# A change to a kernel

A Trainium2 kernel in raw Bass. Each change is traced through the code before it is run; then its result is given, and at the end why.

## The inputs

The reference program's inputs, by name, type and shape:

~~~text
L0_attn_x: float32 [1, 4096, 256]
L0_attn_rms_w: float32 [256]
L0_attn_W_in: float32 [256, 1024]
L0_attn_conv_w: float32 [512, 1, 4]
L0_attn_conv_b: float32 [512]
L0_attn_W_x: float32 [512, 544]
L0_attn_W_dt: float32 [512, 512]
L0_attn_A_log: float32 [512, 16]
L0_attn_W_out: float32 [512, 256]
L0_ffn_w1: float32 [8, 256, 704]
L0_ffn_w3: float32 [8, 256, 704]
L0_ffn_w2: float32 [8, 704, 256]
~~~

## The kernel

This version passes the check below. Parts that the changes do not touch are left out, as marked.

~~~python
import concourse.bass as bass
from concourse import mybir
from contextlib import ExitStack
f32 = mybir.dt.float32
bf16 = mybir.dt.bfloat16
ALU = mybir.AluOpType
ACT = mybir.ActivationFunctionType
def mamba_moe_layer(nc, x, rms_w, W_in, conv_w, conv_b, W_x, W_dt, A_log, W_out, w1, w3, w2, out):
    T, D = x.shape[1], x.shape[2]
    DI, N = A_log.shape
    TAPS = conv_w.shape[2]
    E, _, FF = w1.shape
    P = 128
    TC = T // E
    NT = TC // P
    KD = D // P
    ND = DI // P
    HALO = TAPS - 1
    NG = 2
    GPD = N // NG
    Q = ND * GPD
    NS = Q * NG
    RING = 4
    HC = 4
    LAG = 3
    AHEAD = 3
    SG = 4
# ... lines 28 to 36 stand in the diff
    SN = 2 * NG
    LAG_E = 2
    SWITCH = 24
    FT = FF // P
    FR = FF - FT * P
    W = 2 * N
    assert FR * 2 == P and Q % RING == 0 and Q % HC == 0 and TC == 512 and GPD * NG == N and N % SG == 0
    EPS = 1e-5
    ctx = ExitStack()
    with ctx:
        def sb(name, shape, dt=f32):
            return ctx.enter_context(nc.sbuf_tensor(name, shape, dt))
        def pb(name):
            return ctx.enter_context(nc.psum_tensor(name, [P, TC], f32))
        def sem(name):
            return ctx.enter_context(nc.semaphore(name))
        b_all = sb("b_all", [P, N, TC])
        c_all = sb("c_all", [P, N, TC])
        ring = sb("ring", [P, RING, NG, TC])
        hc = sb("hc", [P, HC, NG, TC])
        dt_ = sb("dt_", [P, ND, TC])
        xs = sb("xs", [P, ND, TC])
        u = sb("u", [P, ND, TC])
        yt = sb("yt", [P, TC])
        sres = [sb(f"sres{b}", [P, ND, TC]) for b in range(2)]
        xin = sb("xin", [P, NT, D])
        xT = sb("xT", [P, KD, TC])
        xpre = sb("xpre", [P, ND, HALO + TC])
        hb = sb("hb", [P, FT + 1, TC])
        x1 = sb("x1", [P, NT, D])
        xn2 = xin
        bc_s = hb[0:W, FT, :]
        w_a = sb("w_a", [P, KD * 2 * DI])
        wbc = sb("wbc", [P, ND, W])
        wout = sb("wout", [P, ND, D])
        cdiag = sb("cdiag", [P, ND, TAPS - 1, P])
        w13 = sb("w13", [P, KD, 2, FT * P])
        w13t = sb("w13t", [P, KD, P])
        w2s = sb("w2s", [P, FT + 1, D])
        ident = sb("ident", [P, P])
        a_neg = sb("a_neg", [P, ND, N])
        cw = sb("cw", [P, ND, TAPS])
        cb = sb("cb", [P, ND])
        rw = sb("rw", [P, KD])
        state = sb("state", [P, Q, NG])
        bn = sb("bn", [P, NT, 6])
        mv = sb("mv", [P, NT, 2])
        bn2 = sb("bn2", [P, NT, 6])
        mv2 = sb("mv2", [P, NT, 2])
        st = sb("st", [P, 3, 8, NT])
        st2 = sb("st2", [P, 4, NT])
        consts = sb("consts", [P, 2, NT])
        taken = sb("taken", [1, 1])
        win = w_a[:, :].rearrange("p (k n) -> p k n", k=KD)
        wc = w_a[:, :].rearrange("p (k n) -> p k n", k=ND)
        wc_kept = nc.dram_tensor("wc_kept", [P, ND * DI], f32, kind="Internal")
        bc_kept = nc.dram_tensor("bc_kept", [W, TC], f32, kind="Internal")
        wx_ld = hb[:, :, :].rearrange("p a b -> p (a b)")[:, 0:ND * (DI + W)].rearrange("p (k n) -> p k n", k=ND)
        wxT = w13[:, :, :, :].rearrange("p k j f -> p (k j f)")[:, 0:ND * DI].rearrange("p (k n) -> p k n", k=ND)
        wc_first = hb[:, 0:ND, :]
        wdt_ld = sres[1][:, :, :]
        ubank = pb("ubank")
        ybank = pb("ybank")
        ebank = [pb("ebank0"), pb("ebank1")]
        gbank = [pb(f"gbank{b}") for b in range(4)]
        NB = len(gbank)
        PLAN = [
            (0, "front", "IN", 0, 2.4), (0, "front", "IN", 1, 1.7), (1, "front", "IN", 2, 2.4), (2, "front", "IN", 3, 2.5),
            (2, "front", "CV", 0, 4.2), (2, "front", "CV", 1, 5.2), (3, "back", "YT", 3, 5.4), (4, "front", "CV", 2, 6.2),
            (5, "back", "M", 0, 9.8), (5, "front", "CV", 3, 6.7), (5, "back", "M", 1, 9.6), (10, "front", "RES", 0, 11.2),
            (10, "front", "RES", 1, 11.4), (10, "front", "RES", 2, 12.2), (11, "front", "RES", 3, 12.4),
            (12, "scan", "YT", 0, 14.4), (12, "front", "BC", 0, 13.7), (14, "back", "OXT", 0, 14.9), (15, "front", "DT", 0, 19.3),
            (15, "back", "GATE", 0, 18.2), (16, "back", "GATE", 1, 17.4), (17, "back", "GATE", 2, 17.7),
            (17, "back", "GATE", 3, 18.4), (18, "back", "GATE", 4, 19.2), (18, "back", "TAIL", 0, 23.5),
            (18, "back", "UP", 0, 20.3), (20, "scan", "YT", 1, 22.0), (21, "back", "UP", 1, 22.2), (21, "back", "UP", 2, 22.4),
            (21, "back", "UP", 3, 23.2), (21, "back", "UP", 4, 23.4), (22, "front", "DT", 1, 27.2), (23, "front", "DT", 2, 25.8),
            (23, "back", "DOWN", 0, 29.2), (27, "back", "DOWN", 1, 32.3), (28, "front", "DT", 3, 33.4),
            (29, "scan", "YT", 2, 31.4), (31, "next", "XT", 0, 31.6)]
# ... lines 115 to 119 left out
        FIRST = [
# ... lines 121 to 125 left out
            (16, "front", "RES", 0, 21.4), (16, "front", "RES", 1, 19.7), (18, "scan", "YT", 0, 19.2),
            (18, "front", "RES", 2, 20.9), (18, "front", "RES", 3, 21.2), (19, "front", "BC", 0, 23.4),
            (20, "front", "DT", 0, 23.5), (21, "scan", "YT", 1, 23.2), (25, "front", "DT", 1, 29.2), (26, "front", "DT", 2, 26.5),
            (27, "front", "DT", 3, 32.4), (29, "scan", "YT", 2, 31.4), (31, "next", "XT", 0, 31.5)]
        FINAL = [
            (3, "back", "YT", 3, 4.4), (4, "back", "M", 0, 8.9), (4, "back", "M", 1, 8.7), (10, "back", "OXT", 0, 10.9),
            (11, "back", "GATE", 0, 13.2), (12, "scan", "YT", 0, 12.9), (12, "back", "GATE", 1, 13.4), (13, "back", "GATE", 2, 14.2),
            (13, "back", "GATE", 3, 14.4), (14, "back", "GATE", 4, 15.2), (14, "back", "TAIL", 0, 16.9), (14, "back", "UP", 0, 16.3),
            (16, "back", "UP", 1, 16.6), (17, "back", "UP", 2, 17.3), (17, "back", "UP", 3, 17.6), (18, "back", "UP", 4, 18.4), (18, "scan", "YT", 1, 19.4),
            (19, "back", "DOWN", 0, 22.9), (20, "back", "DOWN", 1, 23.9), (21, "ahead", "M", 0, 28.9),
            (23, "ahead", "YH", 0, 24.4), (25, "ahead", "YH", 1, 26.2), (26, "ahead", "M", 1, 40.0), (28, "ahead", "OXH", 0, 28.6),
            (28, "ahead", "GT", 0, 29.6), (29, "ahead", "GT", 1, 30.5), (30, "ahead", "YH", 2, 30.9), (30, "ahead", "GT", 2, 31.4),
            (31, "ahead", "UH", 0, 31.9), (31, "ahead", "UH", 1, 34.2)]
        LAST = [
            (0, "back", "UH", 2, 3.2), (2, "back", "YH", 3, 2.9), (4, "back", "DN", 0, 9.0), (6, "back", "OXH", 1, 7.0),
            (7, "back", "DN", 1, 9.2), (8, "back", "GT", 5, 9.6), (8, "back", "UH", 5, 9.8), (9, "back", "GT", 3, 10.2),
            (10, "back", "UH", 3, 11.0), (11, "back", "GT", 4, 11.5), (12, "back", "UH", 4, 12.8), (13, "back", "DN", 2, 14.0),
            (14, "back", "DN", 3, 15.0)]
        BANKS = {"XT": KD, "OXT": KD}
        WHOLE = ("IN", "CV", "RES", "DT", "GATE", "UP", "TAIL", "YT", "XT", "OXT", "M", "DOWN", "OXH")
        PLACE, made, used = {}, [0] * NB, [""] * NB
        out_at = [-100.0] * NB
        def here(part, i):
            if part in ("late", "late x"):
                return i == 0, -1
            if i == -1:
                return (part in ("front", "next"), -1 if part == "front" else -2)
            if part == "ahead":
                return i == E - 1, E
            return {"scan": 0 <= i < E, "back": i >= 1, "front": 0 <= i < E - 1, "next": 0 <= i < E - 2}[part], i
        def plan(i):
            return SETUP if i == -1 else FIRST if i == 0 else LAST if i == E else FINAL if i == E - 1 else PLAN
        for i in range(-1, E + 1):
            added = {k: until for _, _, name, k, until in plan(i) if name == "CV"}
            for at, part, name, k, until in plan(i):
                on, of = here(part, i)
                if name == "CV":
                    continue
                for j in range(BANKS.get(name, 1) if on else 0):
                    b = min(range(NB), key=lambda b: out_at[b])
                    made[b] += 1
                    assert name not in ("M", "DOWN") or used[b] in WHOLE
                    used[b] = name
                    PLACE[of, name, k * BANKS.get(name, 1) + j] = b, made[b]
                    out_at[b] = i * Q + until
                    if name == "IN" and i >= 0:
                        made[b] += 1
                        PLACE[of, "CV", k] = b, made[b]
                        out_at[b] = i * Q + added[k]
        full = [sem(f"full{b}") for b in range(NB)]
        free = [sem(f"free{b}") for b in range(NB)]
        def has_front(i):
            return -1 <= i < E - 1
        def has_scan(i):
            return 0 <= i < E
        def has_back(i):
            return i >= 1
        def has_next(i):
            return i < E - 2
        def wait_full(e, i, name, k):
            b, n = PLACE[i, name, k]
            e.wait_ge(full[b], n)
            return gbank[b]
        def wait_read(e, i, name, k):
            b, n = PLACE[i, name, k]
            e.wait_ge(free[b], n)
        def wait_free(e, i, name, k):
            b, n = PLACE[i, name, k]
            if n > 1:
                e.wait_ge(free[b], n - 1)
            return gbank[b]
        def wait_dt(e, c, d):
            wait_read(e, c - 1, "DT", d)
        def filled(ins, i, name, k):
            ins.then_inc(full[PLACE[i, name, k][0]], 1)
# ... lines 201 to 213 stand in the diff
                ins.then_inc(self.sem, 1)
        x_in, x1_in, w13_in, w2_in, stored, win_in, wc_in, bc_out = (Event(n, k) for n, k in (
            ("x_in", 16), ("x1_in", 16), ("w13_in", 64), ("w2_in", 32), ("stored", 16), ("win_in", 16), ("wc_in", 16), ("bc_out", 16)))
        b_in = [Event(f"b_in{g}", 16) for g in range(N // SG)]
        c_in = [Event(f"c_in{g}", 16) for g in range(N // SG)]
        bn_ok = Event("bn_ok", 1)
        stats = Event("stats", 1)
        roots = Event("roots", 5)
        scales = Event("scales", 1)
        xn_ok = Event("xn_ok", NT)
        halo_ok = Event("halo_ok", 1)
        xs_ok = Event("xs_ok", ND)
        soft = Event("soft", 3 * ND)
# ... lines 227 to 234 stand in the diff
        ch_ok = Event("ch_ok", Q)
        y_ok = Event("y_ok", Q)
        yv_ok = Event("yv_ok", ND)
        x1a_ok = Event("x1a_ok", NT)
        bn2_ok = Event("bn2_ok", 1)
        stats2 = Event("stats2", 1)
        m_ok = Event("m_ok", NT // 2)
        pre_ok = Event("pre_ok", NT // 2)
        roots2 = Event("roots2", 3)
        scales2 = Event("scales2", 1)
        xn2_ok = Event("xn2_ok", NT)
        silu_ok = Event("silu_ok", 3)
# ... lines 247 to 255 stand in the diff
            else:
                bud_ok.wait(e, c, before(dve_bu(c), q) + 1)
        def wait_all_bu(e, c, q):
            bup_ok.wait(e, c, before(pool_bu(c), q))
            bud_ok.wait(e, c, before(dve_bu(c), q))
        def halved(c, q):
            return c == E - 1 and q >= QH
        def spot(c, q):
            if halved(c, q):
                m = q - QH
                return ND // 2 + m // (N // SN) % 2, m % (N // SN) * SN, SN, slice(m // GPD * HF, (m // GPD + 1) * HF)
            return q // GPD, q % GPD * NG, NG, slice(0, TC)
        def scans(c, q):
            return NG * q if not halved(c, q) else NG * QH + SN * (q - QH)
        def tile_of(buf, c, q):
            tile = buf[:, q % RING, :, :]
            return tile.rearrange("p a t -> p (a t)").rearrange("p (n t) -> p n t", n=SN) if halved(c, q) else tile
        def e_of(c, j):
            if c < E - 1 or j < NG * QH:
                return ebank[j % 2][:, :]
            return ebank[j // 2 % 2][:, j % 2 * HF:(j % 2 + 1) * HF]
        def tile_before(c, q, by):
            return (c, q - by) if q >= by else (c - 1, q - by + Q)
        s_small, s_wx_in, s_wdt_in, s_wout_in = sem("s_small"), sem("s_wx_in"), sem("s_wdt_in"), sem("s_wout_in")
        s_id, s_rwl, s_tap = sem("s_id"), sem("s_rwl"), sem("s_tap")
        s_cd = sem("s_cd")
        s_an = sem("s_an")
        s_wk = sem("s_wk")
        s_cw_in = sem("s_cw_in")
        s_wb = sem("s_wb")
        s_wx = sem("s_wx")
        s_tr = sem("s_tr")
        s_pr = sem("s_pr")
        s_wc = sem("s_wc")
        s_cv = sem("s_cv")
        s_hc = sem("s_hc")
        s_hd = sem("s_hd")
        s_si = sem("s_si")
        s_bnh, s_sth, s_rth, s_sch, s_xnh = ([sem(f"s_{n}{h}") for h in range(2)] for n in ("bnh", "sth", "rth", "sch", "xnh"))
        all_states = state[:, :, :].rearrange("p q n -> p (q n)")
        staged = w_a[:, 0:2 * HF].rearrange("p (f t) -> p f t", f=2)
        staged_tail = w_a[FR:P, 2 * HF:3 * HF]
        def summed(c):
            return xin if c == E - 1 else x1
        def normed(c):
            return x1 if c == E - 1 else xn2
        POOL_CONSTS = 10
        spare = (ubank, ybank, *ebank)
        FED = 2
        block = ctx.enter_context(nc.Block())
        def rows(t, c):
            return t[0, bass.ds(c * TC, TC), :].rearrange("(b p) d -> p b d", p=P)
        def run(table, table0, final, last, group, always=False):
            for i in range(E + 1):
                on = {"next": (has_next(i), i + 2, i), "front": (has_front(i), i + 1, i),
                      "late": (i == 0, 0, -1), "late x": (i == 0, 1, -1), "scan": (has_scan(i), i, i), "back": (has_back(i), i - 1, i),
                      "ahead": (i == E - 1, i, E)}
                for q in range(Q):
                    if always or has_scan(i):
                        group(i, q)
                    for at, part, job in (table0 if i == 0 else last if i == E else final if i == E - 1 else table):
                        if at == q and on[part][0]:
                            job(on[part][1], on[part][2])
        @block.sync
        def _(e):
            def load_x(c):
                e.dma_start(xin[:, :, :], rows(x, c)).then_inc(x_in.sem, 16)
            def load_x1(c):
                e.dma_start(summed(c)[:, :, :], rows(x, c)).then_inc(x1_in.sem, 16)
# ... lines 325 to 340 left out
            def load_b(c, g):
                wait_all_bu(e, c - 1, Q - GPD + SQ * (g + 1))
# ... lines 343 to 345 left out
            def load_c(c, g):
                ch_ok.wait(e, c - 1, Q - GPD + SQ * (g + 1))
# ... lines 348 to 366 left out
            def iteration(i):
                if 0 < i < E:
# ... lines 369 to 386 left out
                if has_back(i) and i < E:
                    if i == E - 1:
# ... lines 389 to 410 left out
                if has_back(i) and i < E - 1:
                    stored.wait(e, i - 1)
                    load_x1(i)
            for i in range(E):
                iteration(i)
            for b in range(NT):
                wait_read(e, E, "DN", b)
                e.dma_start(rows(out, E - 1)[:, b:b + 1, :], summed(E - 1)[:, b:b + 1, :]).then_inc(stored.sem, 16)
            e.wait_ge(stored.sem, (E - 1) * 16 + NT * 16)
        @block.gpsimd
        def _(e):
# ... lines 422 to 451 left out
            def bu(c, q):
# ... lines 453 to 456 left out
                if c == 0 and before(POOL_BU_0, q) == before(POOL_BU_0, FED):
                    bup_ok.wait(e, 0, before(POOL_BU_0, FED))
# ... lines 459 to 461 left out
                bup_ok.by(e.tensor_tensor(tile_of(ring, c, q), b_all[:, n:n + many, tok],
                                          u[:, d, tok].unsqueeze(1).broadcast_to([P, many, tok.stop - tok.start]), ALU.mult))
            def group(c, q):
                d, n, many, tok = spot(c, q)
                if (c, q) == (E - 1, Q - 1):
# ... lines 467 to 473 left out
                if r < Q and r in pool_bu(c):
                    bu(c, r)
                elif r >= Q and has_scan(c + 1) and r - Q in pool_bu(c + 1):
                    bu(c + 1, r - Q)
# ... lines 478 to 483 left out
            for q in range(FED, AHEAD):
                if q in POOL_BU_0:
                    bu(0, q)
            table = [(4, "scan", u_of(ND - 1)), (10, "back", back), (21, "next", front), (24, "front", u_of(0)),
# ... lines 488 to 490 left out
            run(table, table0, [(4, "scan", u_of(ND - 1))], [], group)
        @block.vector
        def _(e):
# ... lines 494 to 522 left out
                    last = e.scalar_tensor_tensor(xs[:, d, back:TC], bank[:, 0:TC - back], cw[:, d, k:k + 1], xs[:, d, back:TC],
                                                  ALU.mult, ALU.add)
                    if k > 0:
                        last.then_inc(s_cv, 1)
                        e.wait_ge(s_cv, (TAPS - 2) * d + back)
                read_out(e.tensor_copy(xpre[:, d, 0:HALO], bank[:, TC - HALO:TC]), -1, "IN", d)
            def first_u():
                wait_dt(e, 0, 0)
                u_ok.by(e.tensor_tensor(u[:, 0, :], dt_[:, 0, :], xs[:, 0, :], ALU.mult))
            def feed(q, n):
                u_ok.wait(e, 0, 1)
                bank = wait_full(e, -1, "SEL", q * NG + n)
                read_out(e.tensor_tensor(ring[:, q, n, :], bank[:, :], u[:, 0, :], ALU.mult), -1, "SEL", q * NG + n)
            def fed(c, i):
                for n in range(NG):
                    feed(1, n)
                bud_ok.by(take())
                bud_ok.wait(e, 0, 1)
                bup_ok.by(take())
            def take():
                return e.tensor_copy(taken[:, :], ident[0:1, 0:1])
            def row_stats(c, src, tmp, dst, first, second):
                for b in range(NT):
                    last = e.bn_stats(tmp[:, b, :], src[:, b, :])
                first.by(last)
                first.wait(e, c)
                take()
                for b in range(NT):
                    last = e.bn_aggr(dst[:, b, :], tmp[:, b, :])
                second.by(last)
            def x_stats(c, i):
                x_in.wait(e, c)
                stats.wait(e, c - 1)
                roots.wait(e, c - 1)
                row_stats(c, xin, bn, mv, bn_ok, stats)
            def dt_of(d):
                def job(c, i):
                    soft.wait(e, c, 3 * (d + 1))
                    e_ok.wait(e, c - 1, GPD * NG * (d + 1))
                    u_ok.wait(e, c - 1, d + 1)
                    bank = wait_full(e, i, "DT", d)
                    read_out(e.scalar_tensor_tensor(dt_[:, d, :], bank[:, :], 0.0, xpre[:, d, HALO:HALO + TC], ALU.max, ALU.add), i, "DT", d)
                return job
            def bu(c, q):
                d, n, many, tok = spot(c, q)
                ub_ok.wait(e, c, (ND // 2 + tok.start // HF if halved(c, q) else d) + 1)
                if d == 0 or (c, d) == (0, 1):
                    b_in[n // SG].wait(e, c)
                cb, qb = tile_before(c, q, RING)
                ch_ok.wait(e, cb, qb + 1)
                st_ok.wait(e, cb, qb // 2 + 1)
                ub = ubank[:, (d - ND // 2) * HF:(d - ND // 2 + 1) * HF] if halved(c, q) else ubank[:, :]
                bud_ok.by(e.tensor_tensor(tile_of(ring, c, q), b_all[:, n:n + many, tok],
                                          ub.unsqueeze(1).broadcast_to([P, many, tok.stop - tok.start]), ALU.mult))
            def group(c, q):
                if c > 0 or q >= FED:
                    wait_bu(e, c, q)
                d, n0, many, tok = spot(c, q)
                if tok.start == 0:
                    st_ok.wait(e, c - 1, (d * N + n0) // (2 * NG) + 1)
                else:
                    st_ok.wait(e, c, (q - GPD) // 2 + 1)
                for n in range(many):
                    j = scans(c, q) + n
                    if c == 0 and q == 0:
                        feed(q, n)
                    if c == 0 and q < FED:
                        wait_read(e, -1, "SEL", j)
                    e_ok.wait(e, c, j + 2 - j % 2 if halved(c, q) else j + 1)
                    row = tile_of(ring, c, q)[:, n, :]
# ... lines 593 to 602 stand in the diff
            def gated(d):
                def job(c, i):
                    bank = wait_full(e, i, "YT", d)
                    sr_ok.wait(e, c)
                    mine = sres[c % 2][:, d, :]
                    read_out(e.tensor_tensor(mine, bank[:, :], mine, ALU.mult), i, "YT", d)
                return job
            def m_stats(c, i):
                stats2.wait(e, c - 1)
                scales2.wait(e, c - 1)
                for b in range(NT):
                    bank = wait_full(e, i, "M", b // 2)
                    last = e.bn_stats(bn2[:, b, :], bank[:, b % 2 * D:(b % 2 + 1) * D])
                bn2_ok.by(last)
                bn2_ok.wait(e, c)
                take()
                for b in range(NT):
                    last = e.bn_aggr(mv2[:, b, :], bn2[:, b, :])
                stats2.by(last)
            def last_c(c, i):
                q = Q - 1
                d, n, many, tok = spot(c, q)
                h_ok.wait(e, c, scans(c, q) + many)
                y_ok.wait(e, c, q + 1 - HC)
                e.tensor_tensor(tile_of(hc, c, q)[:, NG:, :], tile_of(ring, c, q)[:, NG:, :], c_all[:, n + NG:n + many, tok], ALU.mult).then_inc(s_hc, 1)
            def gated_half(g):
                def job(c, i):
                    bank = wait_full(e, i, "YH", g)
                    sr_ok.wait(e, c)
                    mine = sres[c % 2][:, ND // 2 + g % 2, g // 2 * HF:(g // 2 + 1) * HF]
                    read_out(e.tensor_tensor(mine, bank[:, 0:HF], mine, ALU.mult), i, "YH", g)
                return job
            def stats_half(h):
                def job(c, i):
                    bank = wait_full(e, i, "M", h)
                    for b in range(2):
                        last = e.bn_stats(bn2[:, 2 * h + b, :], bank[:, b * D:(b + 1) * D])
                    last.then_inc(s_bnh[h], 1)
                    e.wait_ge(s_bnh[h], 1)
                    take()
                    for b in (2 * h, 2 * h + 1):
                        last = e.bn_aggr(mv2[:, b, :], bn2[:, b, :])
                    last.then_inc(s_sth[h], 1)
                return job
            def ahead_hidden(c, i):
                e.wait_ge(s_si, 2)
                wait_read(e, i, "GT", 2)
                tail = hb[FR:P, FT, 0:HF]
                e.tensor_tensor(tail, tail, staged_tail, ALU.mult).then_inc(s_hd, 1)
                wait_read(e, i, "UH", 0)
                e.tensor_tensor(hb[:, 0:2, 0:HF], hb[:, 0:2, 0:HF], staged, ALU.mult).then_inc(s_hd, 1)
            def up_half(i, k, f, many, h):
                bank, mine = wait_full(e, i, "UH", k), hb[:, f:f + many, h * HF:(h + 1) * HF]
                read_out(e.tensor_tensor(mine, mine, bank[:, 0:many * HF].rearrange("p (f t) -> p f t", f=many), ALU.mult), i, "UH", k)
            def normal_last(c, i):
                e.wait_ge(s_rth[1], 3)
                e.tensor_tensor(st2[:, 3, 2:4], st2[:, 2, 2:4], st2[:, 1, 2:4], ALU.mult).then_inc(s_sch[1], 1)
                stored.wait(e, c - 1)
                e.wait_ge(s_sch[1], 1)
                bank = gbank[PLACE[i, "M", 1][0]]
                for b in range(2, NT):
                    e.tensor_scalar(normed(c)[:, b, :], bank[:, (b - 2) * D:(b - 1) * D], st2[:, 1, b:b + 1], st2[:, 3, b:b + 1],
                                    ALU.mult, ALU.add).then_inc(s_xnh[1], 1)
            def turned_last(c, i):
                bank = wait_full(e, i, "OXH", 1)
                read_out(e.tensor_copy(xT[:, :, HF:TC], bank[:, :].rearrange("p (k t) -> p k t", k=KD)), i, "OXH", 1)
            def add_rows(i, b):
                wait_read(e, i, "M", b // 2)
                bank, row = wait_full(e, i, "DN", b), summed(E - 1)[:, b, :]
                read_out(e.tensor_tensor(row, row, bank[:, 0:D], ALU.add), i, "DN", b)
# ... lines 673 to 706 left out
            table = [(4, "back", gated(ND - 1)), (8, "back", m_stats), (12, "scan", gated(0)), (17, "front", dt_of(0)),
                     (19, "next", x_stats), (19, "scan", gated(1)), (20, "back", hidden(0)), (20, "back", hidden(1)),
                     (20, "back", hidden_tail), (21, "back", hidden(2)), (22, "back", hidden(3)), (23, "back", hidden(4)),
                     (26, "front", dt_of(1)), (27, "front", dt_of(2)), (30, "scan", gated(2)),
                     (30, "front", dt_of(ND - 1))]
            table0 = [(0, "late", fed), (4, "late", dt_of(1)), (5, "late", dt_of(2)), (9, "late", dt_of(3)),
                      (19, "next", x_stats), (19, "scan", gated(0)), (23, "scan", gated(1)), (27, "front", dt_of(0)),
                      (27, "front", dt_of(1)), (29, "front", dt_of(2)), (30, "scan", gated(2)), (30, "front", dt_of(ND - 1))]
            final = [(4, "back", gated(ND - 1)), (7, "back", m_stats), (12, "scan", gated(0)), (16, "back", hidden(0)),
                     (16, "back", hidden(1)), (16, "back", hidden_tail), (17, "back", hidden(2)), (17, "back", hidden(3)),
                     (18, "back", hidden(4)), (19, "scan", gated(1)), (24, "ahead", gated_half(0)), (25, "ahead", gated_half(1)),
                     (26, "ahead", stats_half(0)), (30, "ahead", gated_half(2))]
# ... lines 719 to 723 left out
        def _(e):
# ... lines 725 to 731 left out
            def group(c, q):
                d, n0, many, tok = spot(c, q)
                wait_dt(e, c, d)
                for n in range(many):
                    j = scans(c, q) + n
                    h_ok.wait(e, c, j - 1 if not halved(c, q) or j == NG * QH else j - j % 2 - 2)
# ... lines 738 to 747 left out
                if c == E - 1 and q + 1 >= QH:
                    if (q + 1) % GPD == 0 and q + 1 < Q:
                        u_half(c, (q + 1 - QH) // GPD)
                elif q + 1 < Q and (q + 1) % GPD == 0:
                    u_bank(c, d + 1)
                elif q + 1 == Q and has_scan(c + 1):
                    u_bank(c + 1, 0)
            def u_half(c, h):
                u_ok.wait(e, c, ND)
                bud_ok.wait(e, c, before(dve_bu(c), QH + h * GPD))
                ub_ok.by(e.activation(ubank[:, :].rearrange("p (d t) -> p d t", d=ND // 2), u[:, ND // 2:ND, h * HF:(h + 1) * HF], ACT.Copy))
            def u_bank(c, d):
                u_ok.wait(e, c, d + 1)
                bud_ok.wait(e, c, before(dve_bu(c), d * GPD))
# ... lines 762 to 838 left out
            def y_read(d):
                def job(c, i):
                    y_ok.wait(e, c, GPD * (d + 1))
                    if d > 0:
                        wait_full(e, c, "YT", d - 1)
                    elif c > 0:
                        wait_full(e, c, "YT", ND - 1)
                    yv_ok.by(e.activation(yt[:, :], ybank[:, :], ACT.Copy))
                return job
# ... lines 848 to 866 left out
            def residual(*ts):
                def job(c, i):
                    x1_in.wait(e, c)
                    scales.wait(e, c)
                    for t in ts:
                        residual_rows(c, i, t)
                return job
# ... lines 874 to 879 left out
            def y_half(g):
                def job(c, i):
                    y_ok.wait(e, c, QH + N // SN * (g + 1))
                    if g < 2:
                        wait_full(e, c, "YT", 1)
                    else:
                        wait_full(e, i, "YH", g - 2)
                    two = slice(g % 2 * HF, (g % 2 + 1) * HF)
                    yv_ok.by(e.activation(yt[:, two], ybank[:, two], ACT.Copy))
                return job
# ... lines 890 to 913 left out
            def ahead_normal(c, i):
# ... lines 915 to 969 left out
            def down_on(t):
                def job(c, i):
                    xn2_ok.wait(e, c)
                    bank = wait_free(e, i, "DOWN", t)
                    pre_ok.by(e.activation(bank[:, :].rearrange("p (b d) -> p b d", b=2), x1[:, 2 * t:2 * t + 2, :], ACT.Copy))
                return job
            def down_out(t):
                def job(c, i):
                    pre_ok.wait(e, c, t + 1)
                    bank = wait_full(e, i, "DOWN", t)
                    read_out(e.activation(x1[:, 2 * t:2 * t + 2, :], bank[:, :].rearrange("p (b d) -> p b d", b=2), ACT.Copy), i, "DOWN", t)
                return job
            def gate(*fs):
                def job(c, i):
                    for f in fs:
                        move("GATE", f, i, hb[:, f, :])
                return job
            def tails(c, i):
                bank = wait_full(e, i, "TAIL", 0)
                silu_ok.by(e.activation(hb[FR:P, FT, :], bank[0:FR, :], ACT.Copy))
            def gate_silus(c, i):
                e.preload_act_table(ACT.Silu)
                wait_read(e, i, "GATE", FT - 1)
                silu_ok.by(e.activation(hb[:, 0:FT, :], hb[:, 0:FT, :], ACT.Silu))
                silu_ok.wait(e, c, 1)
                silu_ok.by(e.activation(hb[FR:P, FT, :], hb[FR:P, FT, :], ACT.Silu))
                if has_front(i):
                    res_silu(c + 2, i)
                e.preload_act_table_set(LOG_EXP)
            rooted(0, -2)
            scales.wait(e, 0)
            for b in range(NT // 2):
                xn_ok.by(e.activation(xin[:, b, :], xin[:, b, :], ACT.Identity, bias=st[:, 0, 3, b:b + 1], scale=st[:, 0, 4, b:b + 1]))
            e.wait_ge(s_rwl, 16)
            move("XT", 0, -2, xT[:, 0, :], rw[:, 0:1])
            def tap(d):
                bank = wait_full(e, -1, "IN", d)
                e.activation(xs[:, d, :], bank[:, :], ACT.Copy, scale=cw[:, d, HALO:TAPS]).then_inc(s_tap, 1)
            def silu_first(d):
                wait_read(e, -1, "IN", d)
                xs_ok.by(e.activation(xs[:, d, :], xs[:, d, :], ACT.Silu, bias=cb[:, d:d + 1]))
            e.wait_ge(s_cw_in, 16)
            tap(0)
            e.wait_ge(s_small, 32)
            e.activation(a_neg[:, :, :], a_neg[:, :, :], ACT.Exp).then_inc(s_an, 1)
            e.wait_ge(s_an, 1)
            e.activation(a_neg[:, :, :], a_neg[:, :, :], ACT.Copy, scale=-1.0).then_inc(s_an, 1)
            e.wait_ge(s_an, 2)
            e.preload_act_table(ACT.Silu)
            tap(1)
            e.wait_ge(s_tr, ND)
            e.activation(wxT[:, ND - 1, :], spare[ND - 1][:, :], ACT.Copy).then_inc(s_wx, 1)
            tap(2)
            silu_first(0)
            tap(3)
            silu_first(1)
            silu_first(2)
            e.wait_ge(s_wb, 1)
            e.wait_ge(s_pr, 1)
            e.activation(wc_first[:, :, 0:P], ubank[:, :].rearrange("p (k n) -> p k n", k=ND), ACT.Copy).then_inc(s_wc, 1)
            silu_first(3)
            e.preload_act_table_set(LOG_EXP)
            rooted(1, -1)
            softplus(0)(0, -1)
            bc_read(0, -1)
            table = [(0, "front", before_conv(0)), (1, "front", before_conv(1)), (2, "front", before_conv(2)), (2, "back", y_read(ND - 1)),
                     (3, "front", before_conv(3)), (3, "front", convolved(0)), (4, "front", convolved(1)), (5, "front", convolved(2)), (5, "back", residual(0, 1)),
                     (7, "front", convolved(3)), (8, "front", silus), (9, "back", rooted2), (9, "back", m_copy),
                     (10, "scan", y_read(0)), (11, "front", res(0, 1)), (12, "back", normal2), (13, "front", res(2, 3)),
                     (13, "front", bc_read), (14, "back", turned("OXT")), (16, "front", softplus(0)), (17, "back", gate(0, 1)),
                     (18, "back", gate(2, 3)), (18, "scan", y_read(1)), (19, "back", gate(4)), (19, "back", tails),
                     (20, "back", gate_silus), (22, "next", rooted), (24, "front", softplus(1)), (25, "front", softplus(2)),
                     (27, "scan", y_read(2)), (28, "next", normal_rows(0, 1)), (29, "next", normal_rows(2, 3)), (30, "front", softplus(ND - 1)),
                     (31, "next", turned("XT"))]
            table += [(24, "back", down_on(0)), (26, "back", down_on(1)), (29, "back", down_out(0)),
# ... lines 1045 to 1053 stand in the diff
            table0 = [(1, "late", wc_first_part), (2, "scan", first_u), (2, "late", wc_rest(1)), (4, "late", softplus(1)),
                      (4, "late", wc_rest(2)), (5, "late x", normal), (5, "late", softplus(2)), (7, "late", softplus(3)),
                      (10, "late", res(0, 1)), (11, "late", res(2, 3)), (11, "late x", turned("XT")), (13, "scan", y_read(0)),
                      (14, "front", before_conv(0, 1)), (16, "front", convolved(0)), (16, "front", before_conv(2, 3)),
                      (18, "front", convolved(1)), (18, "front", convolved(2)), (19, "front", convolved(3)),
                      (19, "front", silus_first), (20, "scan", y_read(1)), (20, "front", res(0, 1)), (22, "front", res(2, 3)),
                      (24, "front", bc_read), (25, "next", rooted), (25, "front", softplus(0)), (27, "front", softplus(1)),
                      (27, "scan", y_read(2)), (28, "next", normal), (29, "front", softplus(2)), (30, "front", softplus(ND - 1)),
                      (31, "next", turned("XT"))]
            run(table, table0, final, last, group)
        @block.tensor
        def _(e):
            def product(out_ap, terms):
                for n, (a, b) in enumerate(terms):
                    last = e.matmul(out_ap, a, b, start=(n == 0), stop=(n == len(terms) - 1))
                return last
            def cols(n):
                return slice(n * P, (n + 1) * P)
            def turn_block(bank, b, src):
                return e.matmul(bank[:, cols(b)], src, ident[:, :], is_transpose=True, start=(b == 0), stop=(b == NT - 1),
                                skip_group_check=True)
            def add_on(out_ap, terms):
                for n, (a, b) in enumerate(terms):
                    last = e.matmul(out_ap, a, b, start=False, stop=(n == len(terms) - 1), skip_group_check=True)
                return last
            def weights_x(*js):
                e.wait_ge(s_id, POOL_CONSTS)
                e.wait_ge(s_wx_in, 16)
                for j in js:
                    for k in range(ND):
                        last = e.transpose(spare[j][:, cols(k)], wx_ld[:, k, cols(j)], ident[:, :])
                    last.then_inc(s_tr, 1)
            def weights_c():
                e.wait_ge(s_wdt_in, 16)
                e.wait_ge(s_wx, ND)
                for k in range(ND):
                    last = product(ubank[:, cols(k)], [(wxT[:, j, cols(k)], wdt_ld[:, j, 0:P]) for j in range(ND)])
                last.then_inc(s_pr, 1)
            def weights_rest(h):
                def job(c, i):
                    bank = wait_free(e, -1, "WC", h)
                    ks, n = (range(ND), slice(P, 2 * P)) if h == 0 else (range(2 * h - 2, 2 * h), slice(2 * P, DI))
                    for j, k in enumerate(ks):
                        wide = n.stop - n.start
                        last = product(bank[:, j * wide:(j + 1) * wide], [(wxT[:, m, cols(k)], wdt_ld[:, m, n]) for m in range(ND)])
                    filled(last, -1, "WC", h)
                return job
            def spread(n):
                if n == 0:
                    wait_read(e, -1, "BC", 0)
                bank = wait_free(e, -1, "SEL", n)
                filled(e.matmul(bank[:, :], ident[:, n:n + 1].broadcast_to([P, P]), hb[:, FT, :], start=True, stop=True), -1, "SEL", n)
            def due(i, q):
                if i < E - 1 or (i == E - 1 and q < SWITCH):
                    return [tile_before(i, q, LAG)]
                if i == E:
                    return [(E - 1, Q - LAG_E + q)] if q < LAG_E else []
                return [(i, t) for t in range(q - (LAG if q == SWITCH else LAG_E), q - LAG_E + 1)]
            def group(i, q):
                for c, t in due(i, q):
                    if not has_scan(c):
                        continue
                    if halved(c, t):
                        summed_half(c, t)
                    else:
                        summed_whole(c, t)
            def summed_whole(c, q):
                d, k = q // GPD, q % GPD
                if k == 0:
                    yv_ok.wait(e, c, d)
# ... lines 1124 to 1130 left out
            def summed_half(c, q):
                g, k, many = (q - QH) // (N // SN), q % (N // SN), N // SN
# ... lines 1133 to 1135 left out
                for n in range(SN):
                    if (q, n) == (Q - 1, NG):
# ... lines 1138 to 1151 left out
            def y_half(g):
                def job(c, i):
                    yv_ok.wait(e, c, ND // 2 + g + 1)
                    bank = wait_free(e, i, "YH", g)
                    for b in range(2):
                        last = e.matmul(bank[:, cols(b)], yt[:, cols(g % 2 * 2 + b)], ident[:, :], is_transpose=True,
                                        start=(b == 0), stop=(b == 1), skip_group_check=True)
                    filled(last, i, "YH", g)
                return job
# ... lines 1161 to 1243 left out
            def project_in(name, d):
                def job(c, i):
                    if (name, d) == ("IN", 0):
                        if c == 0:
                            win_in.wait(e, c)
                        elif c > 1:
# ... lines 1250 to 1270 left out
            def dt_in(d):
                def job(c, i):
                    if c == 0:
# ... lines 1274 to 1277 left out
                        elif d > 1:
# ... lines 1279 to 1355 left out
            jobs.update({"YH": y_half, "OXH": turn_half, "GT": lambda j: expand_half("GT", j), "UH": lambda j: expand_half("UH", j),
# ... lines 1357 to 1362 left out
            final += [(20, "back", contract_on(0)), (22, "back", contract_on(1)), (22, "ahead", project_part(0, 0, 1)),
                      (25, "ahead", project_part(0, 2)), (25, "ahead", project_part(0, 3)), (26, "ahead", project_part(1, 0, 1)),
                      (31, "ahead", project_part(1, 2))]
# ... lines 1366 to 1390 left out
~~~

## The check

Each version is built for the chip and then run in the instruction-level simulator with its race detector on. The run must end, and the outputs must be finite and agree with the reference within bounds. A version can fail by a data race, a semaphore race, a deadlock, NaN or inf, wrong values, a read of memory that it has not written, or a refusal by the build. The simulator fills memory that was never written with NaN and refuses most reads of bytes that still belong to an earlier tile.

## Change 1, to the kernel above

~~~diff
--- before.py
+++ after.py
@@ -28,9 +28,11 @@
     SQ = SG // NG
     POOL_BU = (1, 4, 7, 10, 11, 14, 17, 18, 21, 22, 23, 24, 27, 29)
     DVE_BU = tuple(q for q in range(Q) if q not in POOL_BU)
+    POOL_BU_1 = tuple(q for q in POOL_BU if q != 10)
+    DVE_BU_1 = tuple(q for q in range(Q) if q not in POOL_BU_1)
     POOL_BU_0 = (1, 2, 6, 8, 12, 13, 18, 19, 22, 23, 28, 30)
     DVE_BU_0 = tuple(q for q in range(Q) if q not in POOL_BU_0)
-    POOL_BU_E = (1, 4, 7, 8, 10, 11, 14, 16, 19, 20, 21, 23, 25, 26, 29)
+    POOL_BU_E = (1, 4, 7, 8, 11, 14, 16, 19, 20, 21, 23, 25, 26, 29)
     DVE_BU_E = tuple(q for q in range(Q) if q not in POOL_BU_E)
     QH = Q // 2
     HF = TC // 2
@@ -201,13 +203,14 @@
         def read_out(ins, i, name, k):
             ins.then_inc(free[PLACE[i, name, k][0]], 1)
         class Event:
-            def __init__(self, name, number, in_first=None):
+            def __init__(self, name, number, in_first=None, in_second=None):
                 self.sem, self.number = sem("s_" + name), number
                 self.in_first = number if in_first is None else in_first
+                self.in_second = number if in_second is None else in_second
             def wait(self, e, c, j=None):
                 if j is None:
                     j = self.in_first if c == 0 else self.number
-                n = c * self.number + j + (self.in_first - self.number if c > 0 else 0)
+                n = c * self.number + j + (self.in_first - self.number if c > 0 else 0) + (self.in_second - self.number if c > 1 else 0)
                 if n > 0:
                     e.wait_ge(self.sem, n)
             def by(self, ins):
@@ -227,8 +230,8 @@
         u_ok = Event("u_ok", ND)
         ub_ok = Event("ub_ok", ND)
         sr_ok = Event("sr_ok", 1)
-        bud_ok = Event("bud_ok", len(DVE_BU), len(DVE_BU_0))
-        bup_ok = Event("bup_ok", len(POOL_BU), len(POOL_BU_0))
+        bud_ok = Event("bud_ok", len(DVE_BU), len(DVE_BU_0), len(DVE_BU_1))
+        bup_ok = Event("bup_ok", len(POOL_BU), len(POOL_BU_0), len(POOL_BU_1))
         e_ok = Event("e_ok", NS)
         h_ok = Event("h_ok", NS)
         st_ok = Event("st_ok", Q // 2)
@@ -247,9 +250,9 @@
         def before(tiles, q):
             return sum(t < q for t in tiles)
         def pool_bu(c):
-            return POOL_BU_0 if c == 0 else POOL_BU_E if c == E - 1 else POOL_BU
+            return POOL_BU_0 if c == 0 else POOL_BU_1 if c == 1 else POOL_BU_E if c == E - 1 else POOL_BU
         def dve_bu(c):
-            return DVE_BU_0 if c == 0 else DVE_BU_E if c == E - 1 else DVE_BU
+            return DVE_BU_0 if c == 0 else DVE_BU_1 if c == 1 else DVE_BU_E if c == E - 1 else DVE_BU
         def wait_bu(e, c, q):
             if q in pool_bu(c):
                 bup_ok.wait(e, c, before(pool_bu(c), q) + 1)
@@ -593,10 +596,10 @@
                     first = d * N + n0 + n
                     h_ok.by(e.tensor_tensor_scan(row, e_of(c, j), row, initial=all_states[:, first:first + 1],
                                                  op0=ALU.mult, op1=ALU.add))
-                if (c, q) == (E - 1, QH):
+                if (c, q) in ((1, 8), (E - 1, QH)):
                     bu(c, q + 1)
                     bu(c, q + 2)
-                elif q + 1 < Q and q + 1 in dve_bu(c) and (c, q) != (E - 1, QH + 1):
+                elif q + 1 < Q and q + 1 in dve_bu(c) and (c, q) not in ((1, 9), (E - 1, QH + 1)):
                     bu(c, q + 1)
                 elif q + 1 == Q and has_scan(c + 1):
                     bu(c + 1, 0)
@@ -1045,9 +1048,9 @@
                       (31, "back", down_out(1))]
             final = [(2, "back", y_read(ND - 1)), (4, "back", residual(0, 1)), (8, "back", rooted2), (8, "back", m_copy), (8, "back", scaled2), (9, "back", normal2),
                      (10, "scan", y_read(0)), (10, "back", turned("OXT")), (13, "back", gate(0, 1)), (14, "back", gate(2, 3)),
-                     (15, "back", gate(4)), (15, "back", tails), (16, "back", gate_silus), (16, "scan", y_read(1)), (19, "back", down_on(0)),
+                     (15, "back", gate(4)), (15, "back", tails), (16, "back", gate_silus), (17, "scan", y_read(1)), (18, "back", down_on(0)),
                      (20, "back", down_on(1)), (21, "ahead", residual(0)), (22, "back", down_out(0)), (23, "ahead", y_half(0)),
-                     (23, "back", down_out(1)), (25, "ahead", y_half(1)), (26, "ahead", residual(1)), (27, "ahead", ahead_normal),
+                     (24, "back", down_out(1)), (25, "ahead", y_half(1)), (26, "ahead", residual(1)), (27, "ahead", ahead_normal),
                      (28, "ahead", ahead_turned), (29, "ahead", y_half(2)), (29, "ahead", ahead_gates(0)),
                      (30, "ahead", ahead_gates(1)), (31, "ahead", ahead_gate_tail), (31, "ahead", ahead_up)]
             last = [(0, "back", ahead_silus), (1, "back", y_half(3)), (3, "back", scales_last), (5, "back", silus_last)]
~~~

### Trace

1. The diff, hunk by hunk.
   - Hunk 1 adds `POOL_BU_1` and `DVE_BU_1`, with tile 10 moved from Pool to Vector, and drops 10 from `POOL_BU_E`.
   - Hunk 2 gives `Event` an `in_second` and a term for `c > 1`.
   - Hunk 3 passes the lengths of the `_1` tuples to `bud_ok` and `bup_ok`.
   - Hunk 4 makes `pool_bu` and `dve_bu` choose the `_1` tuples at `c == 1`.
   - Hunk 5 issues `bu(1, 9)` and `bu(1, 10)` after scan (1, 8), and nothing after scan (1, 9).
   - Hunk 6 moves three ScalarE jobs in `final`: `y_read(1)` from 16 to 17, `down_on(0)` from 19 to 18, `down_out(1)` from 23 to 24. It touches `ybank`, `yt` and the DOWN banks.

2. Sizes. The plans run to q = 31, so Q = 32, with GPD = 8, ND = 4, N = 16, QH = 16 and SN = 4. `POOL_BU` has 14 tiles, `DVE_BU` 18, `POOL_BU_0` 12, `DVE_BU_0` 20. The new `POOL_BU_1` has 13 and `DVE_BU_1` 19. `POOL_BU_E` falls from 15 to 14, and `DVE_BU_E` becomes 18.

3. Is the semaphore arithmetic right? For `bud_ok` at c = 0, n = j. At c = 1, n = 18 + j + (20 - 18) = 20 + j. At c = 2, n = 36 + j + 2 + 1 = 39 + j, and 20 + 19 = 39 increments came before. At c = 3 it is 57 + j, which is 39 + 18. For `bup_ok` at c = 2, n = 28 + j - 2 - 1 = 25 + j, and 12 + 13 = 25. The last chunk's count has no later chunk to offset. The default `j` would be wrong at c = 1 for an event with an `in_second`, but every printed wait on these two events passes `j`: `before(...)`, `before(...) + 1` or 1. For all other events `in_second` equals `number`, so the term is 0. The arithmetic agrees.

4. Is each tile produced exactly once, in the order its count assumes? In chunk 1 Pool's `if r < Q and r in pool_bu(c)` skips r = 10 in group 7. Vector after scan 8 runs `bu(1, 9)` then `bu(1, 10)`; both are in `DVE_BU_1`. After scan 9 the `elif` excludes (1, 9) and the last branch needs q = 31. After scan 10, q + 1 = 11 belongs to Pool. So tiles 9 and 10 are the sixth and seventh Vector tiles after 0, 2, 3, 5, 6 and 8, or rather the seventh and eighth.

5. Correction of that count: Vector's tiles before 9 are 0, 2, 3, 5, 6 and 8, six in all, so `before(dve_bu(1), 9) + 1 = 7` and tile 10 waits for 8. Both match issue order. In the last chunk scan 9 is followed by the ordinary `bu(E-1, 10)`, since (E-1, 9) is in neither exception.

6. Are the operands of `bu(1, 10)` ready? `spot` gives d = 1, n = 4. `ub_ok.wait(e, 1, 2)` needs `u_bank(1, 1)`, which ScalarE issues in group 7; `bu(1, 9)` needs the same. `b_in` is waited only for d = 0; there Vector took tile 2, n = 4, group 1, so the load of b rows 4 to 7 has been waited for on this queue. In the last chunk tile 2 is also Vector's. `u_bank(c, 2)` waits for `before(dve_bu(c), 16)`, now counting tile 10, so `ubank` is not overwritten early.

7. Is ring slot 10 % 4 = 2 free? The previous tile is (1, 6): `ch_ok.wait(e, 1, 7)` and `st_ok.wait(e, 1, 4)` close its readers, the second covering the states of tiles 6 and 7. The write by Vector is then ordered against the earlier scan by those two waits. The next occupant, tile 14 on Pool, comes behind tile 10's scan and multiply.

8. Can the early `bu(1, 10)` deadlock? It stands ahead of scan 9, so nothing it waits for may need scan 9. The product of tile 6 with c needs scan 6, plus `y_ok` of tile 2. That comes from PE group 5, whose summing of c = 1 started behind `yv_ok.wait(e, 1, 0)`, met by the `y_read` at q = 2. The states of 6 and 7 need scan 7 only. ScalarE's exponents wait for `h_ok` at j - 1: tile 9 (j = 18, 19) needs counts 17 and 18, both within scan 8; a state copy behind tile 10's exponents would close a cycle. The lines that copy the states are left out. The passing code has a like wait at (E-1, 16), where tile 18 needs states 14 and 15, but the halved tiles differ there; no printed line makes a cycle.

9. Reload of `b_all`: `load_b` calls `wait_all_bu(e, c - 1, 24 + 2(g + 1))`, counting both engines through the new functions. Tile 10 lies before q = 24 and is included.

10. `y_read(1)` at 17. It waits for `y_ok` 16, which PE gives with tile 15 in group 18 (LAG 3), then YT 0 full. PE's YT 1 job at 18 waits for this read. Does the added ScalarE group 17 ahead of it need anything past that job? Its scans are 36 to 39 and wait for counts 34 and 36, which is scan 16 complete at most. Scan 16 needs tile 16 and the slot of tile 12. None needs YT 1. PE first sums tile 16 in group 19, behind the YT 1 job on its own queue, so `ybank` is not overwritten before the copy.

11. `down_on(0)` at 18. Which bank? Running the allocator through PLAN's tail and FINAL: the banks enter FINAL with DOWN 0, DOWN 1, DT 3 and YT 2. By q = 19 they hold UP 2 (17.3), UP 3 (17.6), UP 4 (18.4), YT 1 (19.4), so DOWN 0 takes UP 2's bank. `wait_free` therefore waits for the read in `hidden(2)`, on Vector at q = 17 behind scan 17. That needs exponents 17, already issued, the silus of ScalarE q = 16, and UP 2 from PE at q = 17. UP 2's bank held GATE 4, read at ScalarE 15. UP 3, next on PE, needs UP 0 read by `hidden(0)` at 16. No part needs ScalarE after 18, so there is no cycle. Per the Trainium skill's PSUM page two engines on one bank and quadrant collide; the free count keeps this write behind the Vector read. `xn2_ok` comes from `normal2` at q = 9, and `pre_ok` is still incremented in order 0, 1.

12. `down_out(1)` at 24. It waits for `pre_ok` 2 and DOWN 1 full, from PE's `contract_on(1)` at 22. Its bank goes next to M 1 of the ahead part (allocated at 26), and `residual(1)` on ScalarE is also at 26. YH 1 takes DOWN 0's bank, freed at 22. PE's YH 0 at 23 uses YT 1's bank. Nothing between 23 and 24 needs DOWN 1 read.

13. Weighing. No new buffer or operand kind appears. The riskiest new access is `bu(1, 10)` writing ring slot 2 one scan early; `ch_ok.wait(e, cb, qb + 1)` and `st_ok.wait(e, cb, qb // 2 + 1)` close it. The residual doubt is the unprinted placement of the state copies. The forecast is a pass.

Verdict before the run: it passes the check (chance of passing: 90 in 100).

### Result

The version passed the check. It also gave the right result on a Trainium2 chip.

## Why change 1 passed

A near version failed with a data race:

~~~text
PsumBankConflict: PSUM bank conflict (core 0): Activation WRITE(ubank) and the earlier DVE READ(ubank) both use PSUM bank 0, partitions 0-31, and nothing orders them: the earlier instruction is DVE instruction #274 and engine Activation is only synchronized with DVE instructions through #273.
Prior Instruction I-2676 : DVE TensorTensor wait:S[s_st_ok]>=30 out=[dt.float32@ring_set+3072:[[4096, 128], [1, 1024]]] in=[dt.float32@b_all_set+7168:[[8192, 128], [1, 1024]], dt.float32@ubank_set:[[512, 128], [0, 2], [1, 512]]] op=AluOpType.mult  update:S[s_bud_ok]++1
[cut]
~~~

From that version to this one:

~~~diff
--- before.py
+++ after.py
@@ -204,11 +204,12 @@
             ins.then_inc(free[PLACE[i, name, k][0]], 1)
         class Event:
-            def __init__(self, name, number, in_first=None):
+            def __init__(self, name, number, in_first=None, in_second=None):
                 self.sem, self.number = sem("s_" + name), number
                 self.in_first = number if in_first is None else in_first
+                self.in_second = number if in_second is None else in_second
             def wait(self, e, c, j=None):
                 if j is None:
                     j = self.in_first if c == 0 else self.number
-                n = c * self.number + j + (self.in_first - self.number if c > 0 else 0)
+                n = c * self.number + j + (self.in_first - self.number if c > 0 else 0) + (self.in_second - self.number if c > 1 else 0)
                 if n > 0:
                     e.wait_ge(self.sem, n)
@@ -230,6 +231,6 @@
         ub_ok = Event("ub_ok", ND)
         sr_ok = Event("sr_ok", 1)
-        bud_ok = Event("bud_ok", len(DVE_BU), len(DVE_BU_0))
-        bup_ok = Event("bup_ok", len(POOL_BU), len(POOL_BU_0))
+        bud_ok = Event("bud_ok", len(DVE_BU), len(DVE_BU_0), len(DVE_BU_1))
+        bup_ok = Event("bup_ok", len(POOL_BU), len(POOL_BU_0), len(POOL_BU_1))
         e_ok = Event("e_ok", NS)
         h_ok = Event("h_ok", NS)
~~~

The weakest place is the cumulative count of the split Vector/Pool products after chunk 1. Chunk 0 gives `bud_ok` 20 increments; chunk 1 now gives 19, not the 18 that `number` assumes. So any wait of chunk 2 must add one more. The line `+ (self.in_second - self.number if c > 1 else 0)`, fed by `len(DVE_BU_1)`, does so: `u_bank(2, 0)` waits for 36 + 0 + 2 + 1 = 39.

The near version lacks the term, so that wait is 38. Its message fits exactly. The Vector read has `b_all_set+7168`, so n = 14; `ring_set+3072` is slot 3; `S[s_st_ok]>=30` is 16 + 14, thus tile (1, 31). That tile is the 39th `bud_ok` increment. ScalarE, synchronized only through #273, may write `ubank` while #274 reads it. The conflict and the bank come from the message; the short count from the code. The PSUM page of the Trainium skill says that two engines on one bank and quadrant at once collide, so the near fault would be real on a chip (not run).

In the near version `bup_ok` at c = 2 would be 26 + j against 25 + j, one too many: a likely stall, which the message does not show. In the kernel before the change chunk 1 had 18 Vector tiles, so the old sum was right.

The trace in hindsight. Step 3 decided it: "20 + 19 = 39 increments came before" is the count the near version misses. Step 13 nevertheless ranks the early `bu(1, 10)` ring write as riskiest.

False steps: step 4, "the sixth and seventh Vector tiles", is the seventh and eighth, as steps 4 and 5 themselves correct. Step 6, "waited only for d = 0": the code also waits at `(c, d) == (0, 1)`; harmless for tile (1, 10).

Left-out lines carry part of step 4 (how Pool sets `r`), step 8 (the state copies) and step 11 (`normal2` as the source of `xn2_ok`). The pass shows no deadlock or race from step 8's early tile or steps 10 to 12's moved jobs in this run.

To carry over. When one chunk's split of work between two engines changes, recompute both cumulative semaphore counts for the next chunk, and check the first wait there that guards a shared bank, here `u_bank(2, 0)`.
